# A change to a kernel

A Trainium2 kernel in raw Bass. Each change is traced through the code before it is run; then its result is given, and at the end why.

## The inputs

From the reference program:

~~~python
kernel_name = 'mk_gnn_preln_d2_gnn_r64_0bffca'
_drawn_inputs = setup_inputs
def setup_inputs(seed: int=0):
    np.random.seed(seed)
    _w = jnp.asarray
    def _rec_inputs():
        import jax
        import jax.numpy as jnp
        _gk = jax.random.key(seed)
        x = -0.0002117 + 1 * jax.random.normal(jax.random.fold_in(_gk, 1), (100000, 256), jnp.float32)
        src = jax.random.randint(jax.random.fold_in(_gk, 2), (25000,), 0, 100000, jnp.int32)
        dst = jax.random.randint(jax.random.fold_in(_gk, 3), (25000,), 0, 100000, jnp.int32)
        _o = jnp.argsort(dst, stable=True)
        src = src[_o]
        dst = dst[_o]
        edge_weight = jax.random.uniform(jax.random.fold_in(_gk, 14), (25000,), jnp.float32, 0.0, 1)
        return (x, src, dst, edge_weight)
    x, src, dst, edge_weight = _rec_inputs()
    def _L0_gnn_setup():
        import jax, jax.numpy as jnp
        import numpy as np
        N = 100000
        E = 50000
        D = 256
        key = jax.random.key(seed)
        ks = jax.random.split(key, 6)
        x = jax.random.normal(ks[0], (N, D), dtype=jnp.float32)
        row = jax.random.randint(ks[1], (E,), 0, N, dtype=jnp.int32)
        col = jax.random.randint(ks[2], (E,), 0, N, dtype=jnp.int32)
        values = jax.random.uniform(ks[3], (E,), dtype=jnp.float32)
        out_norm = jax.random.uniform(ks[4], (N, 1), dtype=jnp.float32)
        in_norm = jax.random.uniform(ks[5], (N, 1), dtype=jnp.float32)
        return {'x': x, 'row': row, 'col': col, 'values': values, 'out_norm': out_norm, 'in_norm': in_norm}
    _L0_gnn_all = _L0_gnn_setup()
    _L0_gnn_in = {k: v for k, v in _L0_gnn_all.items() if k in ()}
    del _L0_gnn_all
    def _L1_gnn_setup():
        import jax, jax.numpy as jnp
        import numpy as np
        N_NODES = 256
        D_FEAT = 256
        N_EDGES = 4096
        HIDDEN = 512
        D_OUT = 256
        key = jax.random.key(seed)
        ks = jax.random.split(key, 5)
        x = jax.random.normal(ks[0], (N_NODES, D_FEAT), dtype=jnp.float32)
        W1 = jax.random.normal(ks[1], (2 * D_FEAT, HIDDEN), dtype=jnp.float32) * (1.0 / np.sqrt(2 * D_FEAT))
        b1 = jnp.zeros((HIDDEN,), dtype=jnp.float32)
        W2 = jax.random.normal(ks[2], (HIDDEN, D_OUT), dtype=jnp.float32) * (1.0 / np.sqrt(HIDDEN))
        b2 = jnp.zeros((D_OUT,), dtype=jnp.float32)
        nn_index = jax.random.randint(ks[3], (2, N_EDGES), 0, N_NODES, dtype=jnp.int64)
        return {'x': x, 'W1': W1, 'b1': b1, 'W2': W2, 'b2': b2, 'nn_index': nn_index, 'k': 16}
    _L1_gnn_all = _L1_gnn_setup()
    _L1_gnn_in = {k: v for k, v in _L1_gnn_all.items() if k in ('W1', 'b1', 'W2', 'b2')}
    del _L1_gnn_all
    return {'x': x, 'src': src, 'dst': dst, 'edge_weight': edge_weight, 'L1_gnn_W1': _L1_gnn_in['W1'], 'L1_gnn_b1': _L1_gnn_in['b1'], 'L1_gnn_W2': _L1_gnn_in['W2'], 'L1_gnn_b2': _L1_gnn_in['b2']}
def setup_inputs(seed=0):
    import zlib
    import numpy as np
    out = dict(_drawn_inputs(seed))
    spreads = {'L1_gnn_b1': (0.0, 0.1), 'L1_gnn_b2': (0.0, 0.1)}
    factors = {}
    for name, (base, spread) in spreads.items():
        noise = np.random.default_rng([zlib.crc32(name.encode()), seed]).standard_normal(out[name].shape)
        drawn = base * np.exp(spread * noise) if base else spread * noise
        out[name] = jnp.asarray(drawn.astype(out[name].dtype))
    for name, factor in factors.items():
        out[name] = (out[name] * factor).astype(out[name].dtype)
    return out
~~~

## The kernel

This version passes the check below. Parts that the changes do not touch are left out, as marked.

~~~python
import concourse.bass as bass
from concourse import mybir
from contextlib import ExitStack
def gnn_preln_two_layers(nc, x, src, dst, edge_weight, w1, b1, w2, b2, out):
    fp32 = mybir.dt.float32
    fp32r = mybir.dt.float32r
    bf16 = mybir.dt.bfloat16
    fp16 = mybir.dt.float16
    i32 = mybir.dt.int32
    ALU = mybir.AluOpType
    ACT = mybir.ActivationFunctionType
    AX = mybir.AxisListType
    P = 128
    N, D = x.shape
    E = src.shape[0]
    HID = w1.shape[1]
    EP = 125
    T = E // EP
    assert EP * T == E
    W = 4
    NB = T // W
    HALF = NB // 2
    G = 2
    ROWS = out.shape[0]
    SPARE = N
    PADKEY = N + W * P
    LO = 128
    C = (PADKEY + P - 1) // LO // P + 1
    KF = 2 * D // P
    KD = D // P
    KH = HID // P
    CW = D + W
    EPS = 1e-5
    BULK = 400
    FLIGHT = 8
    x_flat = x.rearrange("n d -> (n d)").rearrange("(c a w) -> c a w", c=BULK, a=16)
    x1_d = nc.dram_tensor("x1", (ROWS, D), fp32).ap()
    x1_head = x1_d[0:N, :].rearrange("n d -> (n d)").rearrange("(c a w) -> c a w", c=BULK, a=16)
    x1_flat = x1_d.rearrange("n d -> (n d)").rearrange("(c a w) -> c a w", c=BULK, a=16)
    out_flat = out.rearrange("n d -> (n d)").rearrange("(c a w) -> c a w", c=BULK, a=16)
    ZR = ROWS - N
    spare_rows = x1_d[N:ROWS, :].rearrange("(p a) d -> p (a d)", p=100)
    ROUNDS = BULK // FLIGHT
    PREP_ROUNDS = 16
    RING0 = 26
    RING1 = 20
    NE = 4
    LEAD0 = 24
    LEAD1 = 22
    src_rows_d = nc.dram_tensor("src_rows", (T, P), fp32).ap()
    dst_rows_d = nc.dram_tensor("dst_rows", (T, P), fp32).ap()
    hi_rows_d = nc.dram_tensor("hi_rows", (2, T, P), fp16).ap()
    src_rows = src_rows_d.rearrange("(b j) p -> b (j p)", j=W)
    dst_rows = dst_rows_d.rearrange("(b j) p -> b (j p)", j=W)
    hi_rows = hi_rows_d.rearrange("k (b j) p -> b k (j p)", j=W)
    ctx = ExitStack()
    with ctx:
        def sb(name, shape, dt):
            return ctx.enter_context(nc.sbuf_tensor(name, shape, dt))
        def sem(name):
            return ctx.enter_context(nc.semaphore(name))
        keys = sb("keys", [P, 2, T], i32)
        K_SRC, K_DST, K_SLO, K_DLO, K_VAL = range(5)
# ... lines 64 to 75 left out
        row_idx = layer0.enter_context(nc.sbuf_tensor("row_idx", [P, T], i32))
        weight = layer0.enter_context(nc.sbuf_tensor("weight", [P, T], fp32))
        per_edge = layer0.enter_context(nc.sbuf_tensor("per_edge", [P, NB, 5, W], fp32))
        hi_ident = layer0.enter_context(nc.sbuf_tensor("hi_ident", [P, C], fp32))
        lo_iota = layer0.enter_context(nc.sbuf_tensor("lo_iota", [P, LO], fp32))
        later_tile = layer0.enter_context(nc.sbuf_tensor("later_tile", [P, W, W], fp32))
        table = layer0.enter_context(nc.sbuf_tensor("table", [P, C, 2, LO], bf16))
        waited = sem("waited")
        bulk = [sem(f"bulk{k}") for k in range(FLIGHT)]
        bulk_out = [sem(f"bulk_out{k}") for k in range(FLIGHT)]
        with ExitStack() as stage:
            def sb(name, shape, dt):
                return stage.enter_context(nc.sbuf_tensor(name, shape, dt))
            def pb(name, shape, dt):
                return stage.enter_context(nc.psum_tensor(name, shape, dt))
# ... lines 91 to 102 left out
            CH = C * P // 2
# ... lines 104 to 112 left out
            HOTS = 5
            RUN = 2 * HOTS
# ... lines 115 to 146 left out
            @block.sync
            def _(sp):
                sp.wait_ge(padded, 3)
                sp.dma_start(keys[0:EP, 0, :], src.rearrange("(p t) -> p t", t=T)).then_inc(edges_in, 16)
                sp.dma_start(keys[0:EP, 1, :], dst.rearrange("(p t) -> p t", t=T)).then_inc(edges_in, 16)
                sp.dma_start(weight[0:EP, :], edge_weight.rearrange("(p t) -> p t", t=T)).then_inc(edges_in, 16)
                sp.dma_start(w1_f[:], w1.rearrange("(k p) h -> p k h", p=P)).then_inc(weights_in, 16)
                sp.dma_start(w2_f[:], w2.rearrange("(k p) d -> p k d", p=P)).then_inc(weights_in, 16)
                sp.dma_start(b1_f[:], b1.rearrange("(k p) -> k p", p=P)).then_inc(weights_in, 16)
                for a in range(G):
                    sp.dma_start(b2_rows[:, a, :], b2.partition_broadcast(P)).then_inc(weights_in, 16)
                sp.wait_ge(zeroed, 1)
                sp.dma_start(spare_rows, zero_rows[:]).then_inc(rows_out, 16)
                for k in range(FLIGHT):
                    sp.dma_start(x1_head[k], x_flat[k]).then_inc(bulk[k], 16)
                with sp.Fori(1, PREP_ROUNDS) as r:
                    for k in range(FLIGHT):
                        sp.wait_ge(bulk[k], 16 * r)
                        sp.dma_start(x1_head[bass.ds(FLIGHT * r + k, 1)],
                                     x_flat[bass.ds(FLIGHT * r + k, 1)]).then_inc(bulk[k], 16)
            @block.scalar
            def _(act):
                act.wait_ge(weights_in, 80)
                nc.scalar.activation(w1_hi[:, KD:KF, :], w1_f[:, KD:KF, :], ACT.Copy)
                nc.scalar.activation(w2_hi[:], w2_f[:], ACT.Copy)
                act.wait_ge(w_steps, 1)
                nc.scalar.activation(w1_hi[:, 0:KD, :], wd[:], ACT.Copy).then_inc(w_steps, 1)
                act.wait_ge(b1_turned, 1)
                nc.scalar.activation(b1_col[:], ps_b1[:, 0:KH], ACT.Copy)
                act.wait_ge(rows_copied, 2)
                for half, (t0, n) in enumerate(((0, P), (P, T - P))):
                    act.dma_start(src_rows_d[t0:t0 + n, :], rows_f[0:n, 0, half, :]).then_inc(rows_out, 16)
                    act.dma_start(dst_rows_d[t0:t0 + n, :], rows_f[0:n, 1, half, :]).then_inc(rows_out, 16)
                    for key in range(2):
                        act.dma_start(hi_rows_d[key, t0:t0 + n, :],
                                     rows_h[0:n, key, half, :]).then_inc(rows_out, 16)
                act.wait_ge(rows_out, 16 * 9)
            @block.gpsimd
            def _(pool):
                for key in range(2):
                    nc.gpsimd.iota(keys[:, key, :], [[0, T]], base=PADKEY, channel_multiplier=1).then_inc(padded, 1)
                nc.gpsimd.memset(weight[:], 0.0).then_inc(padded, 1)
                nc.gpsimd.memset(zero_rows[:], 0.0).then_inc(zeroed, 1)
                nc.gpsimd.memset(ident[:], 0.0).then_inc(ident_zero, 1)
                pool.wait_ge(ident_zero, 1)
                nc.gpsimd.affine_select(out=ident[:], in_=ident[:], compare_op=ALU.not_equal, fill=1.0,
                                        base=0, pattern=[[-1, P]], channel_multiplier=1).then_inc(idents_made, 1)
                nc.gpsimd.iota(count_iota_i[:], [[1, CH]], base=0, channel_multiplier=0).then_inc(consts, 1)
                nc.gpsimd.iota(lo_iota_i[:], [[1, LO]], base=0, channel_multiplier=0).then_inc(consts, 1)
                nc.gpsimd.iota(hi_ident_i[:], [[P, C]], base=0, channel_multiplier=1).then_inc(consts, 1)
                nc.gpsimd.iota(part_i[:, 0:W], [[P, W]], base=SPARE, channel_multiplier=1).then_inc(consts, 1)
                nc.gpsimd.iota(part_i[:, W:W + 1], [[0, 1]], base=0, channel_multiplier=1).then_inc(consts, 1)
                pool.wait_ge(weights_in, 80)
                nc.gpsimd.tensor_tensor(wd[:], w1_f[:, 0:KD, :], w1_f[:, KD:KF, :], ALU.subtract).then_inc(w_steps, 1)
                pool.wait_ge(w_steps, 2)
                nc.gpsimd.tensor_tensor(w1_lo[:, 0:KD, :], wd[:], w1_hi[:, 0:KD, :].bitcast(fp32), ALU.subtract)
                nc.gpsimd.tensor_tensor(w1_lo[:, KD:KF, :], w1_f[:, KD:KF, :],
                                        w1_hi[:, KD:KF, :].bitcast(fp32), ALU.subtract)
                nc.gpsimd.tensor_tensor(w2_lo[:], w2_f[:], w2_hi[:].bitcast(fp32), ALU.subtract)
# ... lines 206 to 272 left out
            def _(pe):
                pe.wait_ge(copied, 1)
                for h in range(2):
                    nc.tensor.matmul(ps_count[h][:, 0:CH], zero_bf[:, 0:P], zero_bf[:, 0:CH], start=True, stop=False)
                pe.sem_inc(hots_free, HOTS)
                with pe.Fori(0, T // RUN) as r:
                    for j in range(RUN):
                        pe.wait_ge(hots_ready, RUN * r + j + 1)
                        for h in range(2):
                            last = nc.tensor.matmul(ps_count[h][:, 0:CH], hot_lo[:, j % HOTS, h * LO:(h + 1) * LO],
                                                    hot_hi[:, j % HOTS, :], start=False, stop=False)
                        last.then_inc(hots_free, 1)
                for h in range(2):
                    last = nc.tensor.matmul(ps_count[h][:, 0:CH], zero_bf[:, 0:P], zero_bf[:, 0:CH],
                                            start=False, stop=True)
                last.then_inc(counted, 1)
                pe.wait_ge(idents_made, 1)
                for w, what in enumerate((keys_f, hi_f)):
                    for half, (t0, n) in enumerate(((0, P), (P, T - P))):
                        for key in range(2):
                            at = (2 * half + key) * P
                            last = nc.tensor.transpose(ps_rows[w][0:n, at:at + P], what[:, key, t0:t0 + n], ident[:])
                last.then_inc(rows_turned, 1)
                pe.wait_ge(weights_in, 80)
                nc.tensor.transpose(ps_b1[:, 0:KH], b1_f[:], ident[0:KH, 0:KH]).then_inc(b1_turned, 1)
                pe.wait_ge(copied, 2)
                for c in range(C):
                    last = nc.tensor.transpose(ps_tab[c // 4][:, (c % 4) * P:(c % 4 + 1) * P],
                                               node_count[:, c * P:(c + 1) * P], ident[:])
                last.then_inc(tabled, 1)
        with ExitStack() as stage:
            def sb(name, shape, dt):
                return stage.enter_context(nc.sbuf_tensor(name, shape, dt))
            def pb(name, shape, dt):
                return stage.enter_context(nc.psum_tensor(name, shape, dt))
# ... lines 308 to 373 left out
            def _(sp):
                with sp.Fori(PREP_ROUNDS, ROUNDS) as r:
                    for k in range(FLIGHT):
                        sp.wait_ge(bulk[k], 16 * r)
                        sp.dma_start(x1_head[bass.ds(FLIGHT * r + k, 1)],
                                     x_flat[bass.ds(FLIGHT * r + k, 1)]).then_inc(bulk[k], 16)
            @block.gpsimd
            def _(pool):
                nc.gpsimd.memset(msg_hi[:, :, D:CW].bitcast(fp32), 0.0).then_inc(cnt_cols, 1)
                pool.wait_ge(cnt_cols, 1)
                for j in range(W):
                    nc.gpsimd.memset(msg_hi[:, j, D + j:D + j + 1].bitcast(fp32), 1.0).then_inc(cnt_cols, 1)
                pool.sem_inc(ring_free, RING0)
                def gather(b, j):
                    if j == 0 and b >= 2:
                        pool.wait_ge(normed_done, b + 1)
                    pool.indirect_dma_start(
                        out=rows[b % 2][:, j, :], out_offset=None, in_=x,
                        in_offset=bass.IndirectOffsetOnAxis(ap=row_idx[:, W * b + j:W * b + j + 1], axis=0))\
                        .then_inc(rows_in[b % 2], 16)
                def scatter(b):
                    pool.wait_ge(in_ring, b + 1)
                    pool.wait_ge(idx_ready, b + 1)
                    for j in range(W):
                        pool.indirect_dma_start(
                            out=x1_d, out_offset=bass.IndirectOffsetOnAxis(ap=targets_all[:, b, j:j + 1], axis=0),
                            in_=sums_ring[:, b % RING0, j, 0:D], in_offset=None, compute_op=ALU.add)\
                            .then_inc(scattered, 16)
                def scatter_end(b):
                    pool.wait_ge(scattered, 16 * W * (b + 1))
                    pool.sem_inc(ring_free, 1)
                for b in range(LEAD0):
                    for j in range(W):
                        gather(b, j)
                for k in range(FLIGHT):
                    pool.wait_ge(bulk[k], 16 * ROUNDS)
                left = W * (NB - LEAD0)
                for b in range(NB):
                    scatter(b)
                    for n in range(min(left, 5 * b // 2), min(left, 5 * (b + 1) // 2)):
                        gather(LEAD0 + n // W, n % W)
                    scatter_end(b)
            def following(b, t, q):
                return b + 1, t + q, 1 - q
# ... lines 418 to 467 left out
                def inv_root_of(b):
                    dve.wait_ge(root_done, b + 1)
                    nc.vector.reciprocal(inv_root[:], root[:]).then_inc(coef_steps, 1)
# ... lines 471 to 490 left out
                def dup_sum_of(b):
                    dve.wait_ge(idx_steps, 6 * b + 1)
                    nc.vector.tensor_reduce(dup[:], dup_tile[:], AX.X, ALU.add).then_inc(idx_steps, 1)
                def dup_all_of(b, q):
                    dve.wait_ge(idx_steps, 6 * b + 2)
                    nc.vector.tensor_tensor(dup_all[:], dup[:], dup_in[q][:], ALU.add).then_inc(idx_steps, 1)
                def is_dup_of(b):
                    dve.wait_ge(idx_steps, 6 * b + 3)
                    nc.vector.tensor_scalar(is_dup[:], dup_all[:], 0.5, None, ALU.is_gt).then_inc(idx_steps, 1)
                def move_of(b):
                    dve.wait_ge(idx_steps, 6 * b + 4)
                    nc.vector.tensor_tensor(move[:], is_dup[:], to_spare[:], ALU.mult).then_inc(idx_steps, 1)
                def target_of(b, q):
                    dve.wait_ge(idx_steps, 6 * b + 5)
                    nc.vector.tensor_tensor(scatter_f[:], move[:], cols[q][:, K_SRC, :], ALU.add).then_inc(idx_steps, 1)
# ... lines 506 to 509 left out
                def columns_of(b, t, q):
                    nc.vector.tensor_copy(cols[q][:], per_edge[:, bass.ds(b, 1), :, :]).then_inc(cols_ready, 1)
                def step(b, t, q, first=False, last=False):
                    nxt = following(b, t, q)
                    if not last:
                        hots_of(*nxt)
                    degrees_of(b, t, q)
                    same_of(b, t, q)
                    inv_root_of(b)
                    if not first:
                        dup_tiles_of(b - 1, 1 - q)
                    coef_of(b, q)
                    if not first:
                        dup_sum_of(b - 1)
                    later_of(b, q, 0)
                    if not first:
                        dup_all_of(b - 1, 1 - q)
                    later_of(b, q, 1)
                    if not first:
                        is_dup_of(b - 1)
                    later_of(b, q, 2)
                    if not first:
                        move_of(b - 1)
                    later_of(b, q, 3)
                    if not first:
                        target_of(b - 1, 1 - q)
                    if not last:
                        moments_of(*nxt)
                    if not first:
                        keep_target(b - 1)
                    if not last:
                        mean_var_of(*nxt)
                        columns_of(*nxt)
                    dve.wait_ge(dup_in_done, b + 1)
                    dve.sem_inc(src_row_free, 1)
                    low_of(b, t, q)
                    if not last:
                        scales_of(*nxt)
# ... lines 548 to 565 left out
            def _(act):
# ... lines 567 to 581 left out
                def norm(b, t, q):
                    act.wait_ge(shift_done, b + 1)
                    for j in range(W):
                        last = nc.scalar.activation(normed[q][:, j, :], rows[q][:, j, :], ACT.Relu,
                                                    bias=shift[q][:, j:j + 1], scale=rstd[q][:, j:j + 1])
                    last.then_inc(normed_done, 1)
# ... lines 588 to 600 left out
                def to_ring(b, t, q):
# ... lines 602 to 607 left out
                    last.then_inc(in_ring, 1)
                def step(b, t, q, first=False, last=False, load=True):
                    if load:
                        load_hi(b + 2, q)
                    root_of(b, t, q)
                    if not first:
                        to_ring(b - 1, t - 1 + q, 1 - q)
                    message(b, t, q)
                    if load:
                        load_src(b + 2, q)
                    if not last:
                        std_of(*following(b, t, q))
                        norm(*following(b, t, q))
# ... lines 621 to 634 left out
            @block.tensor
            def _(pe):
                pe.sem_inc(deg_ready, 1)
                pe.sem_inc(summed, 1)
                pe.wait_ge(cnt_cols, 1 + W)
                def degrees(b, q):
                    pe.wait_ge(hot_ready, b + 1)
                    if not (isinstance(b, int) and b < 2):
                        pe.wait_ge(deg_picked, b - 1)
                    for k in range(2):
                        for j in range(W):
                            for c in range(C):
                                for part in range(2):
                                    last = nc.tensor.matmul(ps_deg[q][k][:, j * P:(j + 1) * P],
                                                            hot[:, c, k, j * P:(j + 1) * P], table[:, c, part, :],
                                                            start=(c == 0 and part == 0),
                                                            stop=(c == C - 1 and part == 1))
                    last.then_inc(deg_ready, 1)
                def sums(b):
                    pe.wait_ge(same_ready, b + 1)
                    pe.wait_ge(lo_ready, b + 1)
                    if not (isinstance(b, int) and b == 0):
                        pe.wait_ge(in_ring, b)
                    for a in range(W):
                        for j in range(W):
                            nc.tensor.matmul(ps_sum[a][:, 0:CW], same[:, j, a * P:(a + 1) * P], msg_hi[:, j, :],
                                             start=(j == 0), stop=False)
                        for j in range(W):
                            last = nc.tensor.matmul(ps_sum[a][:, 0:D], same[:, j, a * P:(a + 1) * P], msg_lo[:, j, :],
                                                    start=False, stop=(j == W - 1))
                    last.then_inc(summed, 1)
                degrees(0, 0)
                degrees(1, 1)
                sums(0)
                with pe.Fori(0, HALF - 1) as i:
                    degrees(2 * i + 2, 0)
                    sums(2 * i + 1)
                    degrees(2 * i + 3, 1)
                    sums(2 * i + 2)
                sums(NB - 1)
        layer0.close()
        with ExitStack() as stage:
            def sb(name, shape, dt):
                return stage.enter_context(nc.sbuf_tensor(name, shape, dt))
            def pb(name, shape, dt):
                return stage.enter_context(nc.psum_tensor(name, shape, dt))
# ... lines 681 to 700 left out
            after = sb("after", [P, G, G * P], bf16)
            peers_after = sb("peers_after", [P, W, G * P], bf16)
            n_after = sb("n_after", [P, W], fp32)
            e_is_dup = sb("e_is_dup", [P, W], fp32)
            e_to_spare = sb("e_to_spare", [P, W], fp32)
            e_move = sb("e_move", [P, W], fp32)
            e_target = sb("e_target", [P, W], fp32)
            e_targets_all = sb("e_targets_all", [P, NB, W], i32)
            e_ring = sb("e_ring", [P, RING1, W, D], fp32)
            ps_t = [pb(f"ps_t{h}", [P, W * P], fp32) for h in range(2)]
            ps_h = [pb(f"ps_h{h}", [P, W * P], fp32) for h in range(2)]
            out_sum = [sb(f"out_sum{h}", [P, G * D], fp32) for h in range(2)]
            ps_m = [pb(f"ps_m{h}", [P, G * D], fp32) for h in range(2)]
            ps_s = [pb(f"ps_s{h}", [P, G * D], fp32) for h in range(2)]
            ends_in = [sem(f"ends_in{u}") for u in range(NE)]
# ... lines 716 to 726 left out
            mm1_done = sem("mm1_done")
# ... lines 728 to 730 left out
            mm2_done = sem("mm2_done")
# ... lines 732 to 737 left out
            after_made = sem("after_made")
            peers_ready = sem("peers_ready")
            n_after_done = sem("n_after_done")
            e_idx_steps = sem("e_idx_steps")
            e_target_ready = sem("e_target_ready")
            e_summed = sem("e_summed")
            e_in_ring = sem("e_in_ring")
            e_ring_free = sem("e_ring_free")
            e_scattered = sem("e_scattered")
            GROUPS = W // G
            block = stage.enter_context(nc.Block())
            def following(b, t, q, u, v, n=1):
                for _ in range(n):
                    b, t, q, u, v = b + 1, t + q, 1 - q, (u + 1) % NE, v + u // (NE - 1)
                return b, t, q, u, v
            def whole(b):
                return b, b // 2, b % 2, b % NE, b // NE
            QUADS = (NB - 1) // NE - 1
            def first(b):
                return isinstance(b, int) and b == 0
            @block.sync
            def _(sp):
                for k in range(FLIGHT):
                    sp.dma_start(out_flat[k], x1_flat[k]).then_inc(bulk_out[k], 16)
                with sp.Fori(1, ROUNDS) as r:
                    for k in range(FLIGHT):
                        sp.wait_ge(bulk_out[k], 16 * r)
                        sp.dma_start(out_flat[bass.ds(FLIGHT * r + k, 1)],
                                     x1_flat[bass.ds(FLIGHT * r + k, 1)]).then_inc(bulk_out[k], 16)
            @block.gpsimd
            def _(pool):
                pool.sem_inc(e_ring_free, RING1)
                def gather(b, n):
                    end, j = n // W, n % W
                    if n == 0 and b >= NE:
                        pool.wait_ge(turned, KF * (b - NE + 1))
                    at = W * b + j
                    pool.indirect_dma_start(
                        out=ends[b % NE][:, n, :], out_offset=None, in_=x1_d,
                        in_offset=bass.IndirectOffsetOnAxis(ap=keys[:, 1 - end, at:at + 1], axis=0))\
                        .then_inc(ends_in[b % NE], 16)
                def scatter(b, g):
                    pool.wait_ge(e_in_ring, GROUPS * (b + 1) + g + 1)
                    if g == 0:
                        pool.wait_ge(e_target_ready, b + 1)
                    for j in range(G * g, G * g + G):
                        pool.indirect_dma_start(
                            out=out, out_offset=bass.IndirectOffsetOnAxis(ap=e_targets_all[:, b, j:j + 1], axis=0),
                            in_=e_ring[:, b % RING1, j, :], in_offset=None, compute_op=ALU.add)\
                            .then_inc(e_scattered, 16)
                def scatter_end(b, g):
                    pool.wait_ge(e_scattered, 16 * G * (GROUPS * b + g + 1))
                    if g == GROUPS - 1:
                        pool.sem_inc(e_ring_free, 1)
                for b in range(LEAD1):
                    for n in range(2 * W):
                        gather(b, n)
                for k in range(FLIGHT):
                    pool.wait_ge(bulk_out[k], 16 * ROUNDS)
                left = 2 * W * (NB - LEAD1)
                for c in range(GROUPS * NB):
                    scatter(c // GROUPS, c % GROUPS)
                    for n in range(min(left, 5 * c // 2), min(left, 5 * (c + 1) // 2)):
                        gather(LEAD1 + n // (2 * W), n % (2 * W))
                    scatter_end(c // GROUPS, c % GROUPS)
            @block.vector
            def _(dve):
                dve.sem_inc(dst_row_free, 2)
                nc.vector.tensor_copy(dst_f[:], keys[:, 1, :].rearrange("p (b j) -> p b j", j=W))
# ... lines 807 to 812 left out
                def moments_of(b, t, q, u, v, part):
                    if part == 0:
                        dve.wait_ge(ends_in[u], 16 * 2 * W * (v + 1))
                    for r in range(part * W, (part + 1) * W):
                        last = nc.vector.bn_stats(e_moments[:, r, :], ends[u][:, r, :])
                    if part == 1:
                        last.then_inc(e_moments_done, 1)
                def mean_var_of(b, t, q, u, v):
                    dve.wait_ge(e_moments_done, b + 1)
                    dve.sem_inc(waited, 1)
                    for r in range(2 * W):
                        last = nc.vector.bn_aggr(e_mean_var[q][:, r, :], e_moments[:, r, :])
                    last.then_inc(e_var_done, 1)
# ... lines 826 to 831 left out
                def peers_of(b, t, q, u, v):
                    nc.vector.tensor_copy(dst_col[q][:], dst_f[:, bass.ds(b, 1), :])
                    nc.vector.tensor_copy(deg_col[q][:], degree[:, bass.ds(b, 1), :]).then_inc(e_cols_done, 1)
                    dve.wait_ge(e_cols_done, b + 1)
                    nc.vector.tensor_scalar(deg_eps[:], deg_col[q][:], 1e-8, None, ALU.add).then_inc(e_deg_done, 1)
                    dve.wait_ge(dst_row_in[q], 16 * (t + 1))
                    dve.wait_ge(e_summed, GROUPS * b)
                    for j in range(W):
                        g = j // G
# ... lines 841 to 843 left out
                def after_of(b, t, q, u, v):
                    for j in range(W):
                        g = j // G
                        last = nc.vector.scalar_tensor_tensor(
                            peers_after[:, j, :], dst_row[q][:, g * G * P:(g + 1) * G * P], dst_col[q][:, j:j + 1],
                            after[:, j % G, :], ALU.is_equal, ALU.mult, accum_out=n_after[:, j:j + 1])
                    last.then_inc(n_after_done, 1)
                    dve.wait_ge(e_deg_done, b + 1)
                    dve.wait_ge(e_in_ring, GROUPS * b)
                    nc.vector.reciprocal(inv_deg[q][:], deg_eps[:]).then_inc(inv_deg_done, 1)
                    nc.vector.tensor_tensor(e_to_spare[:], spare[:], dst_col[q][:], ALU.subtract)
                def targets_of(b, t, q, u, v):
                    dve.wait_ge(n_after_done, b + 1)
                    dve.sem_inc(dst_row_free, 1)
                    nc.vector.tensor_scalar(e_is_dup[:], n_after[:], 0.5, None, ALU.is_gt).then_inc(e_idx_steps, 1)
                    dve.wait_ge(e_idx_steps, 3 * b + 1)
                    nc.vector.tensor_tensor(e_move[:], e_is_dup[:], e_to_spare[:], ALU.mult).then_inc(e_idx_steps, 1)
                    dve.wait_ge(e_idx_steps, 3 * b + 2)
                    nc.vector.tensor_tensor(e_target[:], e_move[:], dst_col[q][:], ALU.add).then_inc(e_idx_steps, 1)
                    dve.wait_ge(e_idx_steps, 3 * b + 3)
                    dve.sem_inc(waited, 1)
                    nc.vector.tensor_copy(e_targets_all[:, bass.ds(b, 1), :], e_target[:]).then_inc(e_target_ready, 1)
                def hid_low(b, m):
                    dve.wait_ge(hid_hi_done, KH * b + m + 1)
                    nc.vector.tensor_tensor(hid_lo[:, m, :], hid[m % 2][:], hid_hi[:, m, :].bitcast(fp32),
                                            ALU.subtract).then_inc(hid_lo_done, 1)
# ... lines 870 to 873 left out
                def add_b2(b, g):
                    dve.wait_ge(mm2_done, GROUPS * b + g + 1)
                    nc.vector.tensor_tensor(out_sum[g][:], ps_m[g][:], b2_rows[:].rearrange("p a d -> p (a d)"),
                                            ALU.add).then_inc(b2_added, 1)
                def out_low(b, g):
                    dve.wait_ge(out_hi_done, GROUPS * b + g + 1)
                    nc.vector.tensor_tensor(out_lo[:, G * g:G * g + G, :].rearrange("p a d -> p (a d)"), out_sum[g][:],
                                            out_hi[:, G * g:G * g + G, :].rearrange("p a d -> p (a d)").bitcast(fp32),
                                            ALU.subtract).then_inc(out_lo_done, 1)
                def step(b, t, q, u, v, last=False, second=True):
                    it = (b, t, q, u, v)
                    nxt2 = following(*it, n=2)
                    if not last:
                        scales_of(*following(*it))
                    hid_low(b, 0)
                    peers_of(*it)
                    hid_low(b, 1)
                    after_of(*it)
                    hid_low(b, 2)
                    targets_of(*it)
                    hid_low(b, 3)
                    if not last:
                        feat_low(b + 1, 0)
                        feat_low(b + 1, 1)
                    if second:
                        moments_of(*nxt2, 0)
                    add_b2(b, 0)
                    if not last:
                        feat_low(b + 1, 2)
                        feat_low(b + 1, 3)
                    out_low(b, 0)
                    if second:
                        moments_of(*nxt2, 1)
                    add_b2(b, 1)
                    if second:
                        mean_var_of(*nxt2)
                    out_low(b, 1)
# ... lines 911 to 915 left out
                        scales_of(*whole(0))
                for k in range(KF):
                    feat_low(0, k)
                step(*whole(0))
                with dve.Fori(0, QUADS) as i:
                    for n in range(1, NE + 1):
                        step(NE * i + n, 2 * i + n // 2, n % 2, n % NE, i + n // NE)
                for b in range(NE * QUADS + 1, NB):
                    step(*whole(b), last=b == NB - 1, second=b < NB - 2)
            @block.scalar
            def _(act):
                act.sem_inc(e_normed_done, 2)
                act.sem_inc(e_in_ring, GROUPS)
                def load_keys(b, q):
                    act.wait_ge(dst_row_free, b + 1)
                    act.dma_start(dst_row[q][:], dst_rows[bass.ds(b, 1), :].partition_broadcast(P))\
                        .then_inc(dst_row_in[q], 16)
                def std_of(b, t, q, u, v):
                    act.wait_ge(e_var_done, b + 1)
# ... lines 935 to 938 left out
                def norm(b, t, q, u, v, r0, r1):
                    if r0 == 0:
                        act.wait_ge(e_shift_done, b + 1)
                    for r in range(r0, r1):
                        last = nc.scalar.activation(ends[u][:, r, :], ends[u][:, r, :], ACT.Relu,
                                                    bias=e_shift[q][:, r:r + 1], scale=e_rstd[q][:, r:r + 1])
                    if r1 == 2 * W:
                        last.then_inc(e_normed_done, 1)
                def feat_high(b, k):
                    act.wait_ge(turned, KF * b + k + 1)
                    nc.scalar.activation(feat_hi[:, k, :], ps_t[k % 2][:], ACT.Copy).then_inc(feat_hi_done, 1)
                def hid_high(b, m):
                    act.wait_ge(mm1_done, KH * b + m + 1)
                    if not (first(b) and m < 2):
                        act.wait_ge(hid_lo_done, KH * b + m - 1)
                    nc.scalar.activation(hid[m % 2][:], ps_h[m % 2][:], ACT.Relu, bias=b1_col[:, m:m + 1])\
                        .then_inc(relu_done, 1)
                    act.wait_ge(relu_done, KH * b + m + 1)
                    nc.scalar.activation(hid_hi[:, m, :], hid[m % 2][:], ACT.Copy).then_inc(hid_hi_done, 1)
                def out_high(b, g):
                    act.wait_ge(b2_added, GROUPS * b + g + 1)
                    nc.scalar.activation(out_hi[:, G * g:G * g + G, :].rearrange("p a d -> p (a d)"), out_sum[g][:],
                                         ACT.Copy).then_inc(out_hi_done, 1)
                def scale(b, q, g):
                    act.wait_ge(e_summed, GROUPS * (b + 1) + g + 1)
                    act.wait_ge(e_ring_free, b + 1)
                    act.wait_ge(inv_deg_done, b + 1)
                    act.sem_inc(waited, 1)
                    for a in range(G):
                        j = G * g + a
                        last = nc.scalar.activation(e_ring[:, bass.ds(b % RING1, 1), j, :], ps_s[g][:, a * D:(a + 1) * D],
                                                    ACT.Copy, scale=inv_deg[q][:, j:j + 1])
                    last.then_inc(e_in_ring, 1)
                def step(b, t, q, u, v, last=False, load=True):
                    nxt = following(b, t, q, u, v)
                    if not last:
                        std_of(*nxt)
                    hid_high(b, 0)
                    if not last:
                        norm(*nxt, 0, 3)
                    hid_high(b, 1)
                    if not last:
                        norm(*nxt, 3, 6)
                    hid_high(b, 2)
                    if not last:
                        norm(*nxt, 6, 8)
                    hid_high(b, 3)
                    for g in range(GROUPS):
                        if not last:
                            feat_high(b + 1, 2 * g)
                            feat_high(b + 1, 2 * g + 1)
                        if not first(b):
                            scale(b - 1, 1 - q, g)
                        out_high(b, g)
                    if load:
                        load_keys(b + 2, q)
                load_keys(0, 0)
                load_keys(1, 1)
                std_of(*whole(0))
                norm(*whole(0), 0, 2 * W)
                for k in range(KF):
                    feat_high(0, k)
                step(*whole(0))
                with act.Fori(0, QUADS) as i:
                    for n in range(1, NE + 1):
                        step(NE * i + n, 2 * i + n // 2, n % 2, n % NE, i + n // NE)
                for b in range(NE * QUADS + 1, NB):
                    step(*whole(b), last=b == NB - 1, load=b < NB - 2)
                for g in range(GROUPS):
                    scale(NB - 1, 1, g)
            @block.tensor
            def _(pe):
                pe.sem_inc(e_summed, GROUPS)
                def turn(b, u, k):
                    if k == 0:
                        pe.wait_ge(e_normed_done, b + 3)
                    if not (first(b) and k < 2):
                        pe.wait_ge(feat_lo_done, KF * b + k - 1)
                    end, c = k // KD, k % KD
                    for j in range(W):
# ... lines 1019 to 1021 left out
                def mlp_in(b):
                    for m in range(KH):
                        if not (first(b) and m < 2):
                            pe.wait_ge(relu_done, KH * b + m - 1)
                        for k in range(KF):
                            if m == 0:
                                pe.wait_ge(feat_lo_done, KF * b + k + 1)
                            for n, (w, f) in enumerate(((w1_hi, feat_hi), (w1_hi, feat_lo), (w1_lo, feat_hi))):
                                last = nc.tensor.matmul(ps_h[m % 2][:], w[:, k, m * P:(m + 1) * P], f[:, k, :],
                                                        start=(k == 0 and n == 0), stop=(k == KF - 1 and n == 2))
                        last.then_inc(mm1_done, 1)
                def mlp_out(b, g):
                    if g == 0:
                        pe.wait_ge(hid_lo_done, KH * (b + 1))
                    if not first(b):
                        pe.wait_ge(b2_added, GROUPS * (b - 1) + g + 1)
                    for a in range(G):
                        at = (G * g + a) * P
                        for m in range(KH):
                            for n, (h, w) in enumerate(((hid_hi, w2_hi), (hid_hi, w2_lo), (hid_lo, w2_hi))):
                                last = nc.tensor.matmul(ps_m[g][:, a * D:(a + 1) * D], h[:, m, at:at + P], w[:, m, :],
                                                        start=(m == 0 and n == 0), stop=(m == KH - 1 and n == 2))
                    last.then_inc(mm2_done, 1)
                def sums(b, q):
                    pe.wait_ge(peers_ready, b + 1)
                    for g in range(GROUPS):
                        pe.wait_ge(out_lo_done, GROUPS * b + g + 1)
                        pe.wait_ge(e_in_ring, GROUPS * b + g + 1)
                        for a in range(G):
                            for n, part in enumerate((out_hi, out_lo)):
                                for j in range(G * g, G * g + G):
                                    last = nc.tensor.matmul(ps_s[g][:, a * D:(a + 1) * D],
                                                            peers[q][:, j, a * P:(a + 1) * P], part[:, j, :],
                                                            start=(n == 0 and j == G * g),
                                                            stop=(n == 1 and j == G * g + G - 1))
                        last.then_inc(e_summed, 1)
                def step(b, t, q, u, v, last=False):
                    mlp_in(b)
                    if not first(b):
                        sums(b - 1, 1 - q)
                    for g in range(GROUPS):
                        if not last:
                            turn(b + 1, (u + 1) % NE, 2 * g)
                            turn(b + 1, (u + 1) % NE, 2 * g + 1)
                        mlp_out(b, g)
                for k in range(KF):
                    turn(0, 0, k)
                step(*whole(0))
                with pe.Fori(0, QUADS) as i:
                    for n in range(1, NE + 1):
                        step(NE * i + n, 2 * i + n // 2, n % 2, n % NE, i + n // NE)
                for b in range(NE * QUADS + 1, NB):
                    step(*whole(b), last=b == NB - 1)
                sums(NB - 1, 1)
_OUT_SPARE = 800
def kernel(**inputs):
    import numpy as _np
# ... lines 1079 to 1083 left out
    for name in ("x", "src", "dst", "edge_weight", "L1_gnn_W1", "L1_gnn_b1", "L1_gnn_W2", "L1_gnn_b2"):
        a = _np.ascontiguousarray(inputs[name])
        arrays[f"in_{name}"] = a
        args.append(nc.dram_tensor(f"in_{name}", a.shape, _mybir.dt.from_np(a.dtype), kind="ExternalInput").ap())
    nodes, width = inputs["x"].shape
    out = nc.dram_tensor("table_out", (nodes + _OUT_SPARE, width), _mybir.dt.float32, kind="ExternalOutput").ap()
# ... lines 1090 to 1093 left out
~~~

## The check

Each version is built for the chip and then run in the instruction-level simulator with its race detector on. The run must end, and the outputs must be finite and agree with the reference within bounds. A version can fail by a data race, a semaphore race, a deadlock, NaN or inf, wrong values, a read of memory that it has not written, or a refusal by the build. The simulator fills memory that was never written with NaN and refuses most reads of bytes that still belong to an earlier tile. The race detector takes semaphore waits and drains, with what follows from them, as order. Queue order serves between TensorE's matmuls and transposes, except in the row-tile case below; on another engine it does not order a compute instruction's write after an earlier compute instruction's read, whatever the distance. It also counts as data races, when nothing orders them, two engines on one PSUM bank and 32-partition quadrant, reads included; two matmuls from different row tiles of one tiling mode into one bank and quadrant; and two Pool instructions in which different Q7 cores both read or both write the same 16 partitions, the cores being counted from each operand's start partition. A wait on an engine's compute instruction covers its earlier compute instructions. Most reads of SBUF or PSUM bytes last written under another tensor's name are refused, padding included.

## Change 1, to the kernel above

~~~diff
--- before.py
+++ after.py
@@ -43,12 +43,13 @@
     ROUNDS = BULK // FLIGHT
     PREP_ROUNDS = 16
     RING0 = 26
-    RING1 = 20
-    NE = 4
+    BACK = 6
+    NE = 8
     LEAD0 = 24
-    LEAD1 = 22
+    LEAD1 = 24
     src_rows_d = nc.dram_tensor("src_rows", (T, P), fp32).ap()
     dst_rows_d = nc.dram_tensor("dst_rows", (T, P), fp32).ap()
+    sums_d = nc.dram_tensor("sums_d", (NB, P, W * D), fp32).ap()
     hi_rows_d = nc.dram_tensor("hi_rows", (2, T, P), fp16).ap()
     src_rows = src_rows_d.rearrange("(b j) p -> b (j p)", j=W)
     dst_rows = dst_rows_d.rearrange("(b j) p -> b (j p)", j=W)
@@ -706,7 +707,8 @@
             e_move = sb("e_move", [P, W], fp32)
             e_target = sb("e_target", [P, W], fp32)
             e_targets_all = sb("e_targets_all", [P, NB, W], i32)
-            e_ring = sb("e_ring", [P, RING1, W, D], fp32)
+            e_sums = [sb(f"e_sums{q}", [P, W, D], fp32) for q in range(2)]
+            back = [sb(f"back{k}", [P, W, D], fp32) for k in range(BACK)]
             ps_t = [pb(f"ps_t{h}", [P, W * P], fp32) for h in range(2)]
             ps_h = [pb(f"ps_h{h}", [P, W * P], fp32) for h in range(2)]
             out_sum = [sb(f"out_sum{h}", [P, G * D], fp32) for h in range(2)]
@@ -741,8 +743,10 @@
             e_idx_steps = sem("e_idx_steps")
             e_target_ready = sem("e_target_ready")
             e_summed = sem("e_summed")
-            e_in_ring = sem("e_in_ring")
-            e_ring_free = sem("e_ring_free")
+            e_scaled = sem("e_scaled")
+            kept = [sem(f"kept{q}") for q in range(2)]
+            back_in = [sem(f"back_in{k}") for k in range(BACK)]
+            back_free = sem("back_free")
             e_scattered = sem("e_scattered")
             GROUPS = W // G
             block = stage.enter_context(nc.Block())
@@ -764,9 +768,14 @@
                         sp.wait_ge(bulk_out[k], 16 * r)
                         sp.dma_start(out_flat[bass.ds(FLIGHT * r + k, 1)],
                                      x1_flat[bass.ds(FLIGHT * r + k, 1)]).then_inc(bulk_out[k], 16)
+                for b in range(NB):
+                    sp.wait_ge(kept[b % 2], 16 * (b // 2 + 1))
+                    if b >= BACK:
+                        sp.wait_ge(back_free, b - BACK + 1)
+                    sp.dma_start(back[b % BACK][:].rearrange("p j d -> p (j d)"), sums_d[b, :, :])\
+                        .then_inc(back_in[b % BACK], 16)
             @block.gpsimd
             def _(pool):
-                pool.sem_inc(e_ring_free, RING1)
                 def gather(b, n):
                     end, j = n // W, n % W
                     if n == 0 and b >= NE:
@@ -777,27 +786,43 @@
                         in_offset=bass.IndirectOffsetOnAxis(ap=keys[:, 1 - end, at:at + 1], axis=0))\
                         .then_inc(ends_in[b % NE], 16)
                 def scatter(b, g):
-                    pool.wait_ge(e_in_ring, GROUPS * (b + 1) + g + 1)
                     if g == 0:
+                        pool.wait_ge(back_in[b % BACK], 16 * (b // BACK + 1))
                         pool.wait_ge(e_target_ready, b + 1)
                     for j in range(G * g, G * g + G):
                         pool.indirect_dma_start(
                             out=out, out_offset=bass.IndirectOffsetOnAxis(ap=e_targets_all[:, b, j:j + 1], axis=0),
-                            in_=e_ring[:, b % RING1, j, :], in_offset=None, compute_op=ALU.add)\
+                            in_=back[b % BACK][:, j, :], in_offset=None, compute_op=ALU.add)\
                             .then_inc(e_scattered, 16)
                 def scatter_end(b, g):
                     pool.wait_ge(e_scattered, 16 * G * (GROUPS * b + g + 1))
                     if g == GROUPS - 1:
-                        pool.sem_inc(e_ring_free, 1)
+                        pool.sem_inc(back_free, 1)
+                STEPS = 4 * (LEAD1 - NE)
+                PAIRS = W * (LEAD1 - 2)
+                def pace(b, n):
+                    if b == 1 and n == 0:
+                        pool.wait_ge(ends_in[0], 16 * 2 * W)
+                    elif b == 2 and n == 0:
+                        pool.wait_ge(ends_in[1], 16 * 2 * W)
+                    elif b >= 2:
+                        step = (W * (b - 2) + n // 2) * STEPS // PAIRS
+                        c, k = step // 4, step % 4
+                        if k < 2:
+                            pool.wait_ge(mm1_done, KH * c + 2 * k + 2)
+                        else:
+                            pool.wait_ge(mm2_done, GROUPS * c + k - 1)
                 for b in range(LEAD1):
                     for n in range(2 * W):
+                        if n % 2 == 0:
+                            pace(b, n)
                         gather(b, n)
                 for k in range(FLIGHT):
                     pool.wait_ge(bulk_out[k], 16 * ROUNDS)
                 left = 2 * W * (NB - LEAD1)
                 for c in range(GROUPS * NB):
                     scatter(c // GROUPS, c % GROUPS)
-                    for n in range(min(left, 5 * c // 2), min(left, 5 * (c + 1) // 2)):
+                    for n in range(min(left, 9 * c // 4), min(left, 9 * (c + 1) // 4)):
                         gather(LEAD1 + n // (2 * W), n % (2 * W))
                     scatter_end(c // GROUPS, c % GROUPS)
             @block.vector
@@ -849,7 +874,7 @@
                             after[:, j % G, :], ALU.is_equal, ALU.mult, accum_out=n_after[:, j:j + 1])
                     last.then_inc(n_after_done, 1)
                     dve.wait_ge(e_deg_done, b + 1)
-                    dve.wait_ge(e_in_ring, GROUPS * b)
+                    dve.wait_ge(e_scaled, GROUPS * b)
                     nc.vector.reciprocal(inv_deg[q][:], deg_eps[:]).then_inc(inv_deg_done, 1)
                     nc.vector.tensor_tensor(e_to_spare[:], spare[:], dst_col[q][:], ALU.subtract)
                 def targets_of(b, t, q, u, v):
@@ -919,13 +944,13 @@
                 step(*whole(0))
                 with dve.Fori(0, QUADS) as i:
                     for n in range(1, NE + 1):
-                        step(NE * i + n, 2 * i + n // 2, n % 2, n % NE, i + n // NE)
+                        step(NE * i + n, NE // 2 * i + n // 2, n % 2, n % NE, i + n // NE)
                 for b in range(NE * QUADS + 1, NB):
                     step(*whole(b), last=b == NB - 1, second=b < NB - 2)
             @block.scalar
             def _(act):
                 act.sem_inc(e_normed_done, 2)
-                act.sem_inc(e_in_ring, GROUPS)
+                act.sem_inc(e_scaled, GROUPS)
                 def load_keys(b, q):
                     act.wait_ge(dst_row_free, b + 1)
                     act.dma_start(dst_row[q][:], dst_rows[bass.ds(b, 1), :].partition_broadcast(P))\
@@ -959,16 +984,20 @@
                     act.wait_ge(b2_added, GROUPS * b + g + 1)
                     nc.scalar.activation(out_hi[:, G * g:G * g + G, :].rearrange("p a d -> p (a d)"), out_sum[g][:],
                                          ACT.Copy).then_inc(out_hi_done, 1)
-                def scale(b, q, g):
+                def keep(b, q):
+                    act.wait_ge(e_scaled, GROUPS * (b + 2))
+                    act.dma_start(sums_d[bass.ds(b, 1), :, :].rearrange("o p w -> (o p) w"),
+                                  e_sums[q][:].rearrange("p j d -> p (j d)")).then_inc(kept[q], 16)
+                def scale(b, t, q, g):
                     act.wait_ge(e_summed, GROUPS * (b + 1) + g + 1)
-                    act.wait_ge(e_ring_free, b + 1)
+                    if g == 0 and not (isinstance(b, int) and b < 2):
+                        act.wait_ge(kept[q], 16 * t)
                     act.wait_ge(inv_deg_done, b + 1)
-                    act.sem_inc(waited, 1)
                     for a in range(G):
                         j = G * g + a
-                        last = nc.scalar.activation(e_ring[:, bass.ds(b % RING1, 1), j, :], ps_s[g][:, a * D:(a + 1) * D],
+                        last = nc.scalar.activation(e_sums[q][:, j, :], ps_s[g][:, a * D:(a + 1) * D],
                                                     ACT.Copy, scale=inv_deg[q][:, j:j + 1])
-                    last.then_inc(e_in_ring, 1)
+                    last.then_inc(e_scaled, 1)
                 def step(b, t, q, u, v, last=False, load=True):
                     nxt = following(b, t, q, u, v)
                     if not last:
@@ -988,8 +1017,10 @@
                             feat_high(b + 1, 2 * g)
                             feat_high(b + 1, 2 * g + 1)
                         if not first(b):
-                            scale(b - 1, 1 - q, g)
+                            scale(b - 1, t - 1 + q, 1 - q, g)
                         out_high(b, g)
+                    if not first(b):
+                        keep(b - 1, 1 - q)
                     if load:
                         load_keys(b + 2, q)
                 load_keys(0, 0)
@@ -998,14 +1029,16 @@
                 norm(*whole(0), 0, 2 * W)
                 for k in range(KF):
                     feat_high(0, k)
-                step(*whole(0))
-                with act.Fori(0, QUADS) as i:
+                for b in range(NE + 1):
+                    step(*whole(b))
+                with act.Fori(1, QUADS) as i:
                     for n in range(1, NE + 1):
-                        step(NE * i + n, 2 * i + n // 2, n % 2, n % NE, i + n // NE)
+                        step(NE * i + n, NE // 2 * i + n // 2, n % 2, n % NE, i + n // NE)
                 for b in range(NE * QUADS + 1, NB):
                     step(*whole(b), last=b == NB - 1, load=b < NB - 2)
                 for g in range(GROUPS):
-                    scale(NB - 1, 1, g)
+                    scale(NB - 1, (NB - 1) // 2, (NB - 1) % 2, g)
+                keep(NB - 1, (NB - 1) % 2)
             @block.tensor
             def _(pe):
                 pe.sem_inc(e_summed, GROUPS)
@@ -1046,7 +1079,7 @@
                     pe.wait_ge(peers_ready, b + 1)
                     for g in range(GROUPS):
                         pe.wait_ge(out_lo_done, GROUPS * b + g + 1)
-                        pe.wait_ge(e_in_ring, GROUPS * b + g + 1)
+                        pe.wait_ge(e_scaled, GROUPS * b + g + 1)
                         for a in range(G):
                             for n, part in enumerate((out_hi, out_lo)):
                                 for j in range(G * g, G * g + G):
@@ -1069,7 +1102,7 @@
                 step(*whole(0))
                 with pe.Fori(0, QUADS) as i:
                     for n in range(1, NE + 1):
-                        step(NE * i + n, 2 * i + n // 2, n % 2, n % NE, i + n // NE)
+                        step(NE * i + n, NE // 2 * i + n // 2, n % 2, n % NE, i + n // NE)
                 for b in range(NE * QUADS + 1, NB):
                     step(*whole(b), last=b == NB - 1)
                 sums(NB - 1, 1)
~~~

### Trace

**Step 1. The diff, hunk by hunk.**
- Constants: `RING1 = 20` goes, `BACK = 6` comes, `NE` 4→8 and `LEAD1` 22→24. DRAM tensor `sums_d` is (50, 128, 1024) fp32.
- SBUF: `e_ring` is replaced by `e_sums` (2 slots) and `back` (6 slots).
- Semaphores: `e_in_ring` and `e_ring_free` go; `e_scaled`, `kept[2]`, `back_in[6]` and `back_free` come.
- Sync queue: a loop over 50 batches loads `sums_d[b]` into `back[b % 6]`.
- Pool: `scatter` reads `back`, `pace` throttles the lead gathers, and the interleave goes from `5 * c // 2` to `9 * c // 4`.
- Vector: `after_of` waits on `e_scaled`; the loop's t index uses `NE // 2`.
- Scalar: `keep` is new, `scale` gains t and writes `e_sums[q]`, and steps 0 to 8 are unrolled.
- Tensor: `sums` waits on `e_scaled`; the same t index change.

**Step 2. Sizes and space.** T = 25000/125 = 200, NB = 50, KF = KH = 4, GROUPS = 2. `e_ring` took 20·4·256·4 = 81,920 bytes per partition. The new buffers take 8,192 + 24,576. If `ends` (declaration left out) holds NE slots of 8·256·4 = 8,192 bytes, four more add 32,768. The sum is 65,536, below the bytes freed.

**Step 3. Loop indices.** QUADS = 49//8 − 1 = 5. On vector and tensor, the loop covers b = 1..40 and the tail 41..49. For i = 2, n = 5: b = 21, t = 4·2+2 = 10, u = 5, v = 2, which equals `whole(21)`. For n = 8: b = 24, t = 12, u = 0, v = 3, also right. Scalar does 0..8 unrolled, 9..40 in `Fori(1, 5)`, then 41..49. `following` carries v when u = 7. These indices hold.

**Step 4. `e_sums` reuse.** Can `scale` overwrite a slot still being stored? `scale(b, t, q, 0)` waits `act.wait_ge(kept[q], 16 * t)`. For b = 2, t = 1, so batch 0's store has fully completed. Its caller passes `t - 1 + q`: step 9 (t=4, q=1) gives t = 4 for batch 8; step 10 (t=5, q=0) gives 4 for batch 9. Batches 0 and 1 come from unrolled integer steps, so the skipped wait is right. `keep(b)` waits `e_scaled` ≥ 2(b+2); the initial 2 plus 2(b+1) gives exactly that. Only one store per `kept[q]` is in flight, so the Trainium skill's DMA warning about two in-flight DMAs filling one count does not bite.

**Step 5. `sums_d` and `back`.** Sync reads `sums_d[b]` after `kept[b % 2]` ≥ 16(b//2+1), so the store has landed. It refills `back[b % 6]` after `back_free` ≥ b−5, which Pool raises only after the scatters of batch b−6 completed. Pool reads after `back_in[b % 6]` ≥ 16(b//6+1). Every byte has a writer before its first read.

**Step 6. PSUM and `inv_deg`.** `sums(b)` waits `e_scaled` ≥ 2b+g+1, which is `scale(b−1, g)`. `after_of(b)` waits 2b, which is `scale(b−2)` complete. Both match the counts they replace. The removed `e_ring_free` wait guarded a buffer that no longer exists.

**Step 7. Does `pace` stall on gathers not yet issued?** STEPS = 64, PAIRS = 88. A wait at step c for `mm1_done` or `mm2_done` needs batch c+1 gathered: `mlp_in(c)` needs `feat_low(c, 2)`, behind `moments_of(c+1)` on vector; `mlp_out(c, g)` follows `turn(c+1, ...)`, and `mlp_out(c, 0)` needs `b2_added` of c−1, behind `moments_of(c+1)`. For b = 2, n = 6: 3·64//88 = 2, so c = 0, `mm2_done` ≥ 1, needing batch 1, already issued. For b = 3, n = 6: 7·64//88 = 5, so c = 1, k = 1, `mm1_done` ≥ 8, needing batch 2, issued. Last, b = 23, n = 6: 87·64//88 = 63, c = 15, k = 3, `mm2_done` ≥ 32, needing batch 16. In general c ≤ b−2, so the lead loop proceeds. The gather's own `turned` wait for b−8 lies no further ahead.

**Step 8. What does `scatter(b, 0)` now require?** It waits `back_in`, hence `kept`, hence `keep(b)`. `keep(b)` sits on scalar after the whole group loop of `step(b+1)`, so after `out_high(b+1, 0)` and `out_high(b+1, 1)`. `out_high(b+1, 0)` waits `b2_added` ≥ 2(b+1)+1. On vector, `add_b2(b+1, 0)` comes after `moments_of(*nxt2, 0)` of step b+1, which is batch b+3 and waits `ends_in[u]` ≥ 128(v+1): all eight gathers of batch b+3. So `scatter(b, 0)` needs batch b+3 wholly gathered, while b+1 < 48.

**Step 9. Are those gathers issued first?** Before `scatter(b, 0)`, at c = 2b, Pool has issued n < min(208, 9·2b//4) beyond batch 23.
- b = 0: nothing extra is needed; batch 3 is in the lead.
- b = 24: 9·48//4 = 108, so 13 whole batches, through 36; need 27.
- b = 44: 9·88//4 = 198, 24 batches, through 47; need 47.
- b = 45: 9·90//4 = 202, 25 batches, through 48; need 48.
- b = 46: 9·92//4 = 207, still 25 whole batches, through 48; need 49.

**Step 10. Checking b = 46 exactly.** At c = 91 the range is 9·91//4 = 204 to 207, so n = 204, 205, 206. Gather n = 207 is batch 24 + 207//8 = 49, its eighth gather. It belongs to c = 92's range (207 to 208), which follows `scatter(46, 0)`. That scatter waits `back_in[4]` ≥ 16·8, the load of batch 46.

Vector's tail `step(*whole(47), second=47 < 48)` has second true. `following` twice from u = 7, v = 5 gives u = 1, v = 6, so `moments_of` waits `ends_in[1]` ≥ 896. Batches 1, 9, 17, 25, 33, 41 and 49 supply 896 only with all eight gathers of 49; without n = 207 the count cannot pass 880. `add_b2(47, 0)` lies behind it, so `b2_added` never reaches 95, scalar stays in `out_high(47, 0)` and `keep(46)` is never issued. Sync waits on `kept[0]` ≥ 16·24, and Pool waits on `back_in[4]`. The cycle is closed and independent of timing.

**Step 11. Was this cycle present before?** The old scatter waited on `e_in_ring`, raised inside the group loop, and 5·92//2 = 230 exceeded its 224 gathers, so batch 49 was all issued by then. The slower rate plus the later `keep` creates the cycle.

**Step 12. Left-out code.** The unseen bodies (`turn`, `feat_low`, `scales_of` and others) cannot issue Pool's gather n = 207, so they do not break the cycle.

**Step 13. Weighing.** The buffer handoffs close by their semaphores. The stall at batch 46 is certain on every schedule: Pool, sync, scalar and vector wait in a ring with one gather of batch 49 still unissued. The forecast is that the run will hang near its end.

Verdict before the run: it deadlocks (chance of passing: 3 in 100).

### Result

The version deadlocked.

~~~text
DeadlockException: Deadlock detected!
simulate(): machine quiescent with 55 timeline(s) still parked — deadlock:
  core 0 I-11760: parked on SemWait { wait: SyncWait { sync_type: semaphore, id: 187, ant_name: Some("feat_lo_done"), wait_mode: sem_ge_imm, wait_value: Some(195), wait_reg: None }, receive_overhead_ns: 29 }
  core 0 I
~~~

## Trying a fix

Step 10 found this fault. The cut message shows `feat_lo_done` at 195, fitting `mlp_in(48)` at k = 2. Vector, parked in `moments_of` for batch 49, has raised 194. Gather n = 207 must precede `scatter(46, 0)`; the `9 * c // 4` rate withholds it.

~~~diff
--- before.py
+++ after.py
@@ -823,5 +823,5 @@
                 for c in range(GROUPS * NB):
                     scatter(c // GROUPS, c % GROUPS)
-                    for n in range(min(left, 9 * c // 4), min(left, 9 * (c + 1) // 4)):
+                    for n in range(min(left, 7 * c // 3), min(left, 7 * (c + 1) // 3)):
                         gather(LEAD1 + n // (2 * W), n % (2 * W))
                     scatter_end(c // GROUPS, c % GROUPS)
~~~

Before `scatter(b, 0)` the bound is now 14 * b // 3, against a need of 8 * (b - 20) gathers: 210 against 200 at b = 45, 214 against 208 at b = 46. All 208 gathers therefore precede it. A gather's own `turned` wait looks eight batches back, whose inputs are already issued, and scalar no longer waits on Pool. Space is unchanged. The remaining risk is a race or a fault in the last batches that the deadlock hid. Chance of passing: 90 in 100.

The patched version passed the check.

The run confirms that issuing the gathers earlier removes the deadlock; the patched version was not run on a chip. The patch cures the fault and adds no wait. It keeps the change's buffers and `pace`, and gives up only part of the slower rate. The forecast's "scalar no longer waits on Pool" is too wide: the wait on `e_ring_free` is gone, but scalar's `norm` still depends on Pool's gathers.

## Why change 1 failed

The rule comes from the code: Pool runs its program in order, so every gather that the wait of `scatter(b, 0)` depends on has to stand before it. Before the change, `scale(b, 0)` came ahead of `out_high(b + 1, 0)`, so only `scatter(b, 1)` reached through that call to batch b+3, and the rate of `5 * c // 2` had issued it. A chip would hang too (not run), since these waits are in the program.

The trace in hindsight. The forecast was right. Step 10 decided it, and Steps 8 and 9 supply the chain from `keep` to batch b+3 and the counts at b = 44, 45 and 46, which recount as written.

The patched version keeps `keep`, `pace`, `back` and `e_sums`, which supports the closures of Steps 4 to 7 in the simulator. Step 2's size of `ends` and Step 12's view of left-out bodies rested on unseen lines. So did the try's count of 194 for `feat_lo_done`: the body of `feat_low` is left out, and its one increment per call is inferred from the waits on that semaphore.

To carry over. When a store and reload is put between a producer and a queue that also issues the producer's prefetches, find how many batches ahead the new wait reaches. Then count the interleaved prefetches before each such wait, up to the last batches, where one missing gather suffices to close the cycle.
